# A change to a kernel

A Trainium2 kernel in raw Bass. Each change is traced through the code before it is run; then its result is given, and at the end why.

## The inputs

From the reference program:

~~~python
kernel_name = 'mk_seq_preln_d2_jaxref_r4_27be50'
~~~

The reference program's inputs, by name, type and shape:

~~~text
L0_attn_x: float32 [2, 2048, 256]
L0_attn_Wq: float32 [256, 256]
L0_attn_Wk: float32 [256, 256]
L0_attn_Wv: float32 [256, 256]
L0_attn_Wo: float32 [256, 256]
L0_attn_gw: float32 [1, 16]
L0_attn_sw: float32 [1, 16]
L0_ffn_w1: float32 [256, 1024]
L0_ffn_b1: float32 [1024]
L0_ffn_w2: float32 [1024, 256]
L0_ffn_b2: float32 [256]
L1_attn_Wq: float32 [256, 128]
L1_attn_Wk: float32 [256, 128]
L1_attn_Wv: float32 [256, 256]
L1_attn_gk_w1: float32 [256, 16]
L1_attn_gk_w2: float32 [16, 128]
L1_attn_gk_b2: float32 [128]
L1_attn_Wg: float32 [256, 256]
L1_attn_g_norm_w: float32 [64]
L1_attn_Wo: float32 [256, 256]
L1_ffn_router_weight: float32 [8, 256]
L1_ffn_correction_bias: float32 [8]
L1_ffn_w_gate: float32 [8, 256, 128]
L1_ffn_w_up: float32 [8, 256, 128]
L1_ffn_w_down: float32 [8, 128, 256]
L1_ffn_sw_gate: float32 [256, 128]
L1_ffn_sw_up: float32 [256, 128]
L1_ffn_sw_down: float32 [128, 256]
~~~

## The kernel

This version passes the check below. Parts that the changes do not touch are left out, as marked.

~~~python
import concourse.bass as bass
from concourse import mybir
from contextlib import ExitStack
P = 128
B, L, D = 2, 2048, 256
UT = 512
NT = UT // P
NU = B * L // UT
KT = D // P
F1 = 1024
NF = F1 // P
H0, D0 = 16, 16
HH = P // D0
H1, DK, DV = 4, 32, 64
NE, IE = 8, 128
EPS = 1e-5
GCLIP = 1e-6
LOG_GCLIP = -13.815510557964274
GATE_NORM = 16.0
SPREAD = 43.0
def layout(parts):
    at, out = 0, {}
    for name, cols in parts:
        out[name] = at
        at += cols
    return out, at
W1, W1_COLS = layout([("k", KT * D), ("gate", P), ("v", KT * D), ("q", KT * D), ("o", KT * D),
                      ("w1", KT * F1), ("w2", NF * D)])
W2, W2_COLS = layout([("router", KT * NE)]
                     + [(f"{n}{e}", KT * IE) for e in range(NE + 1) for n in ("wg", "wu", "wd")])
WG, WG_COLS = layout([("q", KT * 128), ("k", KT * 128), ("vg", KT * 512), ("w1", KT * 16), ("o", KT * D)])
SM, SM_COLS = layout([("swbd", P), ("gkw2", P), ("ident", P), ("causal", P), ("bd16", P), ("bd32", D),
                      ("hm16", HH), ("hm32", H1), ("tri", NE * NE), ("sel", NE), ("b1", NF), ("gkb", 1),
                      ("gnw", DV), ("b2", D), ("cbias", NE)])
PIECE = 1024
def pieces(cols):
    return [(a, min(PIECE, cols - a)) for a in range(0, cols, PIECE)]
def _l0_uses():
    out = ["K0", "Z0", "K1", "Z1", "R0", "V0", "R1", "V1"]
    for hf in range(2):
        out += [f"Q{hf}", f"KT{hf}", f"dS{hf}"] + [f"A{hf}{c}{g}" for c in range(NT) for g in range(2)]
    return out + ["xT0", "xT1", "W0", "W1"]
USES = {
# ... lines 44 to 49 left out
RING = {"l0": 2, "l1": 2, "ffn": 3, "moe": 3}
for _s, _u in USES.items():
    assert len(_u) % RING[_s] == 0
def build(nc, x, wm1, wm2, wg, small, scratch, out):
    f32, f32r = mybir.dt.float32, mybir.dt.float32r
    ALU = mybir.AluOpType
    ACT = mybir.ActivationFunctionType
    AX = mybir.AxisListType
    ctx = ExitStack()
    with ctx:
        def sb(name, shape, dt=f32):
            return ctx.enter_context(nc.sbuf_tensor(name, shape, dt))
        sems = {}
        def S(name):
            if name not in sems:
                sems[name] = ctx.enter_context(nc.semaphore(name))
            return sems[name]
        START_AT_ONE = ["free_A0", "free_A1", "free_B0", "free_B1", "free_B2", "accB_free", "ffn_hl", "ffn_dn",
                        "sto0", "sto1"]
        def at(name, n):
            return n + 1 if name in START_AT_ONE else n
        def wait(eng, name, n):
            if not (isinstance(n, int) and n <= 0):
                eng.wait_ge(S(name), at(name, n))
        MCOLS = max(W1_COLS, W2_COLS)
# ... lines 75 to 81 left out
        zeros = sb("zeros", [P, 1])
# ... lines 83 to 90 left out
        qp = sb("qp", [P, UT])
        qx = sb("qx", [P, 2, 4, P])
        VX = 4 * (P + D0)
        vx = sb("vx", [P, 2, VX + 64])
        vtok = sb("vtok", [P, NT, D])
# ... lines 96 to 119 left out
        psA = [ctx.enter_context(nc.psum_tensor(f"psA{i}", [P, UT], f32)) for i in range(2)]
        accA = ctx.enter_context(nc.psum_tensor("accA", [P, UT], f32))
        psB = [ctx.enter_context(nc.psum_tensor(f"psB{i}", [P, UT], f32)) for i in range(3)]
        accB = [ctx.enter_context(nc.psum_tensor(f"accB{i}", [P, UT], f32)) for i in range(2)]
        def col(name, n, rows=P):
            return sm[0:rows, SM[name]:SM[name] + n]
# ... lines 126 to 143 left out
            def claim(self, eng):
                wait(eng, self.free, self.n)
            def filled(self, eng):
                eng.wait_ge(S(self.full), self.n + 1)
            def emptied(self, eng):
                eng.wait_ge(S(self.free), at(self.free, self.n + 1))
        STREAM = {"l0": "a", "l1": "a", "ffn": "b", "moe": "b"}
        LAST_XT = {"l0": "Q1", "ffn": f"h{NF - 1}", "l1": "k", "moe": "u8"}
        def seq(kind, u):
            return (NU if kind in ("l1", "moe") else 0) + u
        def xt_unused(eng, kind, u):
            if kind == "ffn":
                wait(eng, "ffn_dn", u * NF)
            elif isinstance(u, int) and u == 0:
                if kind in ("l1", "moe"):
                    k = "l0" if kind == "l1" else "ffn"
                    Use(k, NU - 1, LAST_XT[k]).filled(eng)
            else:
                Use(kind, u - 1, LAST_XT[kind]).filled(eng)
        def bc(ap, axis, shape):
            return ap.unsqueeze(axis).to_broadcast(shape)
        def flat(ap):
            return ap.rearrange("p a b -> p (a b)")
        def mm3(pe, psum, wh, wl, xh, xl, first, last):
            pe.matmul(psum, wh, xh, start=first, stop=False, skip_group_check=True)
            pe.matmul(psum, wh, xl, start=False, stop=False, skip_group_check=True)
            return pe.matmul(psum, wl, xh, start=False, stop=last, skip_group_check=True)
        def proj(pe, psum, t, wh, wl, at, stride, m):
            for k in range(KT):
                c = at + k * stride
                last = mm3(pe, psum, wh[:, c:c + m], wl[:, c:c + m], ln[t]["h"][:, k, :], ln[t]["l"][:, k, :],
                           k == 0, k == KT - 1)
            return last
        def ln_dve(dve, kind, u, xsrc):
# ... lines 178 to 183 left out
            dve.tensor_tensor(df[:, :], st[:, :, 1], st[:, :, 4], ALU.subtract).then_inc(S(f"df_{t}"), 1)
            dve.tensor_tensor(mv[:, :, 0], st[:, :, 1], st[:, :, 4], ALU.add).then_inc(S(f"sm_{t}"), 1)
            dve.tensor_tensor(mv[:, :, 1], st[:, :, 2], st[:, :, 5], ALU.add).then_inc(S(f"m2_{t}"), 1)
            dve.wait_ge(S(f"df_{t}"), n * 2 + 1)
            dve.tensor_tensor(df[:, :], df[:, :], df[:, :], ALU.mult).then_inc(S(f"df_{t}"), 1)
            dve.wait_ge(S(f"sm_{t}"), n * 2 + 1)
            dve.tensor_scalar(mv[:, :, 0], mv[:, :, 0], 0.5, None, ALU.mult).then_inc(S(f"sm_{t}"), 1)
            dve.wait_ge(S(f"m2_{t}"), n + 1)
            dve.wait_ge(S(f"df_{t}"), n * 2 + 2)
            dve.scalar_tensor_tensor(out=mv[:, :, 1], in0=df[:, :], scalar=D / 4.0, in1=mv[:, :, 1], op0=ALU.mult,
                                     op1=ALU.add).then_inc(S(f"mv_{t}"), 1)
        def norm_dve(dve, kind, u, xsrc):
            t, n = STREAM[kind], seq(kind, u)
# ... lines 197 to 199 left out
            for j in range(NT):
# ... lines 201 to 205 left out
                dve.tensor_scalar(d["xn"][:, j % 2, :], xsrc[:, j, :], d["mv"][:, j, 0:1], d["rs"][:, j:j + 1],
                                  ALU.subtract, ALU.mult).then_inc(S(f"xn_{t}"), 1)
        def ln_act(act, kind, u):
            t, n = STREAM[kind], seq(kind, u)
            d = ln[t]
            act.wait_ge(S(f"mv_{t}"), n + 1)
            act.activation(d["rs"][:, :], d["mv"][:, :, 1], ACT.Ln, bias=cst[:, 0:1], scale=1.0 / D).then_inc(S(f"lv_{t}"), 1)
            act.wait_ge(S(f"lv_{t}"), n + 1)
            act.activation(d["rs"][:, :], d["rs"][:, :], ACT.Exp, scale=-0.5).then_inc(S(f"rs_{t}"), 1)
        def xt_names(kind):
            if kind == "ffn":
                return [(f"xT{h}{f}", f, 2 * h, 2) for h in range(2) for f in range(KT)]
            return [(f"xT{f}", f, 0, NT) for f in range(KT)]
# ... lines 219 to 235 left out
        def xt_act(act, kind, u):
            t = STREAM[kind]
            xt_unused(act, kind, u)
            for name, f, j0, nj in xt_names(kind):
                use = Use(kind, u, name)
                use.filled(act)
                act.activation(ln[t]["h"][:, f, j0 * P:(j0 + nj) * P], use.ps[:, 0:nj * P], ACT.Copy)\
                   .then_inc(S(f"xh_{kind}"), 1)
        def xt_dve(dve, kind, u):
            t = STREAM[kind]
            names = xt_names(kind)
            for i, (name, f, j0, nj) in enumerate(names):
                use = Use(kind, u, name)
                dve.wait_ge(S(f"xh_{kind}"), u * len(names) + i + 1)
                dve.tensor_tensor(ln[t]["l"][:, f, j0 * P:(j0 + nj) * P], use.ps[:, 0:nj * P],
                                  ln[t]["h"][:, f, j0 * P:(j0 + nj) * P], ALU.subtract).then_inc(S(use.free), 1)
        def xt_ready(pe, kind, u):
            for name, *_ in xt_names(kind):
                Use(kind, u, name).emptied(pe)
        def wo_pe(pe, kind, u, wh, wl, at):
            for i in range(2):
                use = Use(kind, u, f"W{i}")
                use.claim(pe)
                for jj in range(2):
                    j = 2 * i + jj
                    for k in range(KT):
                        last = mm3(pe, use.ps[:, jj * D:(jj + 1) * D], oh[:, k, j * P:(j + 1) * P],
                                   ol[:, k, j * P:(j + 1) * P], wh[:, at + k * D:at + (k + 1) * D],
                                   wl[:, at + k * D:at + (k + 1) * D], jj == 0 and k == 0, jj == 1 and k == KT - 1)
                last.then_inc(S(use.full), 1)
        def wo_dve(dve, kind, U):
            u, p, q = U
            wait(dve, f"sto{p}", 16 * (q + (NU // 2 if kind == "l1" else 0)))
            for i in range(2):
                use = Use(kind, u, f"W{i}")
                use.filled(dve)
                dve.tensor_tensor(flat(x1[:, p, 2 * i:2 * i + 2, :]), flat(x0[:, p, 2 * i:2 * i + 2, :]),
                                  use.ps[:, :], ALU.add).then_inc(S(use.free), 1)
        def x1_ready(eng, kind, u):
            for i in range(2):
                Use(kind, u, f"W{i}").emptied(eng)
        def n0(u, hf, c, g):
            return u * 16 + hf * 8 + c * 2 + g
        def l0_pe(pe, U, s):
            u, p, q = U
            if s == 1:
                xt_pe(pe, "l0", u)
            elif s in (2, 3):
                hf = s - 2
                if s == 2:
                    xt_ready(pe, "l0", u)
                    if isinstance(u, int) and u == 0:
                        pe.wait_ge(S("w_lo"), L0_PIECES)
                use = Use("l0", u, f"K{hf}")
                use.claim(pe)
                proj(pe, use.ps[:, :], "a", mh, ml, W1["k"] + hf * P, D, P).then_inc(S(use.full), 1)
                use = Use("l0", u, f"Z{hf}")
                use.claim(pe)
                c = W1["gate"]
                mm3(pe, use.ps[:, :], mh[:, c:c + P], ml[:, c:c + P], ln["a"]["h"][:, hf, :],
                    ln["a"]["l"][:, hf, :], True, True).then_inc(S(use.full), 1)
            elif s in (4, 5):
                hf = s - 4
                use = Use("l0", u, f"R{hf}")
                use.claim(pe)
                Use("l0", u, f"K{hf}").emptied(pe)
                pe.matmul(use.ps[:, :], col("swbd", P), kf[:, hf, :], start=True, stop=True)\
                  .then_inc(S(use.full), 1)
                use = Use("l0", u, f"V{hf}")
                use.claim(pe)
                for i in range(2):
                    j = 2 * hf + i
                    for k in range(KT):
                        c = W1["v"] + k * D
                        last = mm3(pe, use.ps[:, i * D:(i + 1) * D], ln["a"]["h"][:, k, j * P:(j + 1) * P],
                                   ln["a"]["l"][:, k, j * P:(j + 1) * P], mh[:, c:c + D], ml[:, c:c + D],
                                   i == 0 and k == 0, i == 1 and k == KT - 1)
                last.then_inc(S(use.full), 1)
            elif s in (6, 12):
                hf = (s - 6) // 6
                use = Use("l0", u, f"Q{hf}")
                use.claim(pe)
                proj(pe, use.ps[:, :], "a", mh, ml, W1["q"] + hf * P, D, P).then_inc(S(use.full), 1)
                if hf == 1:
                    l0_out(pe, U, 0, NT - 1)
            elif s in (7, 13):
                hf = (s - 7) // 6
                use = Use("l0", u, f"KT{hf}")
                use.claim(pe)
                pe.wait_ge(S("l0_kw"), u * 2 + hf + 1)
                for c in range(NT):
                    last = pe.transpose(use.ps[:, c * P:(c + 1) * P], kf[:, hf, c * P:(c + 1) * P], ident)
                last.then_inc(S(use.full), 1)
            elif s in (8, 14):
                hf = (s - 8) // 6
                use = Use("l0", u, f"dS{hf}")
                use.claim(pe)
                Use("l0", u, f"KT{hf}").emptied(pe)
# ... lines 334 to 347 left out
        def l0_scores(pe, U, hf, c):
            u = U[0]
            for g in range(2):
                use = Use("l0", u, f"A{hf}{c}{g}")
                use.claim(pe)
                pe.wait_ge(S("l0_qx"), n0(u, hf, c, g) + 1)
                pe.matmul(use.ps[:, :], kf[:, hf, c * P:(c + 1) * P], flat(qx[:, g, :, :]), start=True,
                          stop=True).then_inc(S(use.full), 1)
        def l0_out(pe, U, hf, c):
            u, p, q = U
            o = accA[:, c * P:(c + 1) * P]
            if c == 0:
                wait(pe, "l0_ol", u * 2 + hf)
                state = st0[:, p, hf, :]
            else:
                pe.wait_ge(S("l0_sx"), u * 6 + hf * 3 + c)
                state = sx[:, c - 1, :]
            pe.matmul(o, state, qp[:, c * P:(c + 1) * P], start=c == 0, stop=False,
                      skip_group_check=True).then_inc(S("l0_inter"), 1)
            for g in range(2):
                m = n0(u, hf, c, g)
                pe.wait_ge(S("l0_vx"), m + 1)
                Use("l0", u, f"A{hf}{c}{g}").emptied(pe)
                for h in range(4):
                    last = pe.matmul(o, vx[:, g, h * P:(h + 1) * P], am[:, (2 * c + g) % 4, h * P:(h + 1) * P],
                                     start=False, stop=c == NT - 1 and g == 1 and h == 3, skip_group_check=True)
                last.then_inc(S("l0_av"), 1)
        def l0_act(act, U, s):
            u, p, q = U
# ... lines 377 to 412 left out
            elif s in (13, 18):
                hf = 0 if s == 13 else 1
                act.wait_ge(S("l0_av"), n0(u, hf, NT - 1, 1) + 1)
                if not (isinstance(u, int) and u == 0):
                    Use("l0", u - 1, "W1").filled(act)
                act.activation(oh[:, hf, :], accA[:, :], ACT.Copy).then_inc(S("l0_oh"), 1)
        def l0_dve(dve, U, s):
# ... lines 420 to 426 left out
            elif s in (2, 3):
                hf = s - 2
                use = Use("l0", u, f"Z{hf}")
                use.filled(dve)
                dve.tensor_scalar(t1[:, hf, :], use.ps[:, :], LOG_GCLIP, None, ALU.max).then_inc(S(use.free), 1)
            elif s in (4, 5):
                hf = s - 4
                m = u * 2 + hf + 1
                dve.wait_ge(S("l0_nlg"), m)
                dve.tensor_tensor_scan(t1[:, hf, :], t1[:, hf, :], zeros[:, 0:1].to_broadcast([P, UT]),
                                       cum[:, p, hf:hf + 1], ALU.add, ALU.add).then_inc(S("l0_cum"), 1)
                use = Use("l0", u, f"R{hf}")
                use.filled(dve)
                dve.wait_ge(S("l0_er"), m)
                dve.tensor_tensor(kf[:, hf, :], kf[:, hf, :], use.ps[:, :], ALU.mult).then_inc(S(use.free), 1)
                dve.wait_ge(S("l0_cum"), m)
                dve.tensor_copy(cum[:, p, hf:hf + 1], t1[:, hf, UT - 1:UT]).then_inc(S("l0_car"), 1)
# ... lines 444 to 446 left out
            elif s in (6, 12):
                hf = (s - 6) // 6
                m = u * 2 + hf + 1
                if hf == 0:
                    for h in range(2):
                        dve.wait_ge(S("l0_lg"), m + h)
                        dve.tensor_tensor(t3[:, h, :], t3[:, h, :], t1[:, h, :], ALU.add).then_inc(S("l0_sum"), 1)
                    for h in range(2):
                        dve.wait_ge(S("l0_ew"), m + h)
                        dve.tensor_tensor(kf[:, h, :], kf[:, h, :], t3[:, h, :], ALU.mult).then_inc(S("l0_kw"), 1)
                use = Use("l0", u, f"Q{hf}")
                use.filled(dve)
                wait(dve, "l0_inter", u * 8 + hf * 4)
                dve.wait_ge(S("l0_gc"), m)
                dve.scalar_tensor_tensor(out=qp[:, :], in0=gg[:, hf, :], scalar=GCLIP, in1=use.ps[:, :],
                                         op0=ALU.add, op1=ALU.mult).then_inc(S(use.free), 1)
            elif s in (7, 13):
                hf = (s - 7) // 6
# ... lines 465 to 469 left out
            elif s in (8, 14):
# ... lines 471 to 473 left out
                use.filled(dve)
                wait(dve, "l0_inter", u * 8 + hf * 4)
                dve.tensor_tensor(dst[:, :].rearrange("p (c e) -> p c e", c=NT),
                                  use.ps[:, :].rearrange("p (c e) -> p c e", c=NT),
                                  bc(col("bd16", P), 1, [P, NT, P]), ALU.mult).then_inc(S(use.free), 1)
                use.emptied(dve)
                dve.tensor_tensor(sx[:, 0, :], st0[:, p, hf, :], dst[:, 0:P], ALU.add).then_inc(S("l0_sx"), 1)
                for c in range(1, NT - 1):
                    dve.wait_ge(S("l0_sx"), m + c)
# ... lines 483 to 496 left out
                wo_dve(dve, "l0", U)
        def l0_mask(dve, U, hf, c):
            u = U[0]
            for g in range(2):
                use = Use("l0", u, f"A{hf}{c}{g}")
                use.filled(dve)
                wait(dve, "l0_av", n0(u, hf, c, g) - 3)
                dve.tensor_tensor(am[:, (2 * c + g) % 4, :].rearrange("p (h t) -> p h t", h=4),
                                  use.ps[:, :].rearrange("p (h t) -> p h t", h=4),
                                  bc(causal, 1, [P, 4, P]), ALU.mult).then_inc(S(use.free), 1)
        def l0_low(dve, U, hf):
            dve.wait_ge(S("l0_oh"), U[0] * 2 + hf + 1)
            dve.tensor_tensor(ol[:, hf, :], accA[:, :], oh[:, hf, :], ALU.subtract).then_inc(S("l0_ol"), 1)
        def l0_pool(pool, U, s):
            u, p, q = U
            if s not in (7, 8, 9, 10, 13, 14, 15, 16):
                return
            hf, c = (s - 7) // 6, (s - 7) % 6
            for g in range(2):
                m = n0(u, hf, c, g)
                Use("l0", u, f"Q{hf}").emptied(pool)
                if c == 0:
                    if not (isinstance(u, int) and u == 0 and hf == 0):
                        Use("l0", u - 1 if hf == 0 else u, f"A{1 - hf}{NT - 1}{g}").filled(pool)
                else:
                    Use("l0", u, f"A{hf}{c - 1}{g}").filled(pool)
                h0 = 4 * g
                pool.tensor_tensor(qx[:, g, :, :], bc(qp[:, c * P:(c + 1) * P], 1, [P, 4, P]),
                                   bc(col("hm16", HH)[:, h0:h0 + 4], 2, [P, 4, P]), ALU.mult)\
                    .then_inc(S("l0_qx"), 1)
            for g in range(2):
                m = n0(u, hf, c, g)
                Use("l0", u, f"V{c // 2}").emptied(pool)
                wait(pool, "l0_av", m - 1)
                d = vx[:, g, g * 64:g * 64 + VX].rearrange("p (h x) -> p h x", x=P + D0)[:, :, 0:D0]
                at = hf * P + g * 64
                v = vtok[:, c, at:at + 64].rearrange("p (h e) -> p h e", e=D0)
                pool.tensor_tensor(d, v, bc(zeros[:, 0:1], 2, [P, 4, D0]), ALU.add).then_inc(S("l0_vx"), 1)
        def ffn_pe(pe, U, s):
            u, p, q = U
            if s == 1:
                xt_pe(pe, "ffn", u)
            elif s >= 2:
                j = s - 2
                if j == 0:
                    xt_ready(pe, "ffn", u)
                    if isinstance(u, int) and u == 0:
                        pe.wait_ge(S("w_lo"), M1_PIECES)
                if j < NF:
                    use = Use("ffn", u, f"h{j}")
                    use.claim(pe)
                    proj(pe, use.ps[:, :], "b", mh, ml, W1["w1"] + j * P, F1, P).then_inc(S(use.full), 1)
                if j >= 2:
                    i = j - 2
                    pe.wait_ge(S("ffn_hl"), at("ffn_hl", u * NF + i + 1))
                    down_pe(pe, "ffn", u, i, NF, W1["w2"] + i * D, "ffn_dn")
        def down_pe(pe, kind, u, i, n, at, done):
            if i == 0:
                wait(pe, "accB_free", seq(kind, u) * 2)
            for j in range(NT):
                last = mm3(pe, accB[j // 2][:, (j % 2) * D:(j % 2 + 1) * D], hh[:, i % 2, j * P:(j + 1) * P],
                           hl[:, i % 2, j * P:(j + 1) * P], mh[:, at:at + D], ml[:, at:at + D],
                           i == 0 and j % 2 == 0, i == n - 1 and j % 2 == 1)
            last.then_inc(S(done), 1)
        def ffn_act(act, U, s):
# ... lines 562 to 566 left out
            elif s - 2 < NF:
                j = s - 2
                use = Use("ffn", u, f"h{j}")
                use.filled(act)
                wait(act, "ffn_hl", u * NF + max(j - 1, 0))
                act.activation(hfull[:, j % 2, :], use.ps[:, :], ACT.Gelu, bias=col("b1", NF)[:, j:j + 1])\
                   .then_inc(S(use.free), 1)
        def ffn_dve(dve, U, s):
# ... lines 575 to 581 left out
            elif s - 2 < NF:
                j = s - 2
                Use("ffn", u, f"h{j}").emptied(dve)
                wait(dve, "ffn_dn", u * NF + max(j - 1, 0))
                dve.tensor_copy(hh[:, j % 2, :], hfull[:, j % 2, :]).then_inc(S("ffn_hh"), 1)
                dve.wait_ge(S("ffn_hh"), u * NF + j + 1)
                dve.tensor_tensor(hl[:, j % 2, :], hfull[:, j % 2, :], hh[:, j % 2, :], ALU.subtract)\
                   .then_inc(S("ffn_hl"), 1)
            elif s == 11:
                dve.wait_ge(S("ffn_xb"), u + 1)
                dve.wait_ge(S("ffn_dn"), at("ffn_dn", u * NF + NF))
                resid_dve(dve, U)
        def resid_dve(dve, U):
            p = U[1]
            for i in range(2):
                x = flat(x1[:, p, 2 * i:2 * i + 2, :])
                dve.tensor_tensor(x, x, accB[i][:, :], ALU.add).then_inc(S("accB_free"), 1)
        def ffn_pool(pool, U, s):
            u, p, q = U
            if s == 1:
                pool.wait_ge(S("xn_b"), seq("ffn", u) * NT + NT)
                pool.tensor_tensor(x1[:, p, :, :], x1[:, p, :, :], bc(col("b2", D), 1, [P, NT, D]), ALU.add)\
                    .then_inc(S("ffn_xb"), 1)
        def l1_pe(pe, U, s):
# ... lines 606 to 608 left out
            elif s == 2:
                xt_ready(pe, "l1", u)
                if isinstance(u, int) and u == 0:
                    pe.wait_ge(S("w_lo"), M1_PIECES + G_PIECES)
                use = Use("l1", u, "low")
                use.claim(pe)
                proj(pe, use.ps[0:16, :], "a", gh, gl, WG["w1"], 16, 16).then_inc(S(use.full), 1)
                l1_vg(pe, U, 0)
            elif s == 3:
# ... lines 618 to 630 left out
            elif s == 7:
                wait(pe, "l1_acc", u * 3)
                Use("l1", u, "k").emptied(pe)
                for c in range(NT):
# ... lines 635 to 669 left out
        def l1_vg(pe, U, c):
            use = Use("l1", U[0], f"vg{c}")
            use.claim(pe)
            for k in range(KT):
                w = WG["vg"] + k * 512
                last = mm3(pe, use.ps[:, :], ln["a"]["h"][:, k, c * P:(c + 1) * P],
                           ln["a"]["l"][:, k, c * P:(c + 1) * P], gh[:, w:w + 512], gl[:, w:w + 512],
                           k == 0, k == KT - 1)
            last.then_inc(S(use.full), 1)
# ... lines 679 to 692 left out
        def l1_act(act, U, s):
# ... lines 694 to 703 left out
            elif s == 3:
                use = Use("l1", u, "zg")
                use.filled(act)
                act.activation(t1[:, 0, :], use.ps[:, :], ACT.Abs, bias=col("gkb", 1)).then_inc(S("l1_ab"), 1)
                act.activation(t2[:, 0, :], use.ps[:, :], ACT.Relu, bias=ngkb[:, 0:1], scale=-1.0)\
                   .then_inc(S(use.free), 1)
                act.wait_ge(S("l1_ab"), u + 1)
                act.activation(t1[:, 0, :], t1[:, 0, :], ACT.Exp, scale=-1.0).then_inc(S("l1_ea"), 1)
                act.wait_ge(S("l1_ea"), u + 1)
                act.activation(t1[:, 0, :], t1[:, 0, :], ACT.Ln, bias=1.0).then_inc(S("l1_la"), 1)
                l1_gate_act(act, U, 1)
            elif s == 4:
                act.wait_ge(S("l1_dm"), u + 1)
                act.activation(dec[:, :], dmid[:, :], ACT.Exp, scale=1.0 / GATE_NORM).then_inc(S("l1_dec"), 1)
                act.wait_ge(S("l1_ex"), u + 1)
                act.activation(t1[:, 0, :], t2[:, 0, :], ACT.Exp, scale=-1.0 / GATE_NORM).then_inc(S("l1_eq"), 1)
                act.activation(t3[:, 0, :], t2[:, 0, :], ACT.Exp, scale=1.0 / GATE_NORM).then_inc(S("l1_ek"), 1)
                l1_gate_act(act, U, 2)
            elif s == 5:
                l1_gate_act(act, U, 3)
            elif s in (10, 12):
                i = (s - 10) // 2
                m = u * 2 + i + 1
                act.wait_ge(S("l1_o"), u * NT + 2 * i + 2)
                act.activation(kf[:, 1, :], accA[:, :], ACT.Square).then_inc(S("l1_sq"), 1)
                act.wait_ge(S("l1_ss"), m)
                act.activation(rr[:, i, :], ss[:, i, :], ACT.Ln, scale=1.0 / DV, bias=cst[:, 0:1])\
                   .then_inc(S("l1_ls"), 1)
                act.wait_ge(S("l1_ls"), m)
                act.activation(rr[:, i, :], rr[:, i, :], ACT.Exp, scale=-0.5).then_inc(S("l1_rr"), 1)
            elif s == 13:
                if isinstance(u, int) and u == 0:
                    Use("l0", NU - 1, "W1").filled(act)
                else:
                    Use("l1", u - 1, "W1").filled(act)
                for f in range(KT):
                    use = Use("l1", u, f"oT{f}")
                    use.filled(act)
                    act.activation(oh[:, f, :], use.ps[:, :], ACT.Copy).then_inc(S("l1_oh"), 1)
        def l1_gate_act(act, U, c):
            u = U[0]
            m = u * NT + c + 1
            use = Use("l1", u, f"vg{c}")
            use.filled(act)
            act.activation(vtok[:, c, :], use.ps[:, 0:D], ACT.Copy).then_inc(S("l1_v"), 1)
            act.activation(gate1[:, c, :], use.ps[:, D:2 * D], ACT.Exp, scale=-1.0).then_inc(S("l1_g1"), 1)
            act.wait_ge(S("l1_g1"), m)
            act.activation(gate1[:, c, :], gate1[:, c, :], ACT.Ln, bias=1.0).then_inc(S("l1_g2"), 1)
            act.wait_ge(S("l1_g2"), m)
            act.activation(gate1[:, c, :], gate1[:, c, :], ACT.Exp, scale=-1.0).then_inc(S("l1_g3"), 1)
        def l1_gate_dve(dve, U, c):
            u = U[0]
            use = Use("l1", u, f"vg{c}")
            dve.wait_ge(S("l1_g3"), u * NT + c + 1)
            dve.tensor_tensor(gate1[:, c, :], gate1[:, c, :], use.ps[:, D:2 * D], ALU.mult)\
               .then_inc(S(use.free), 1)
        def l1_dve(dve, U, s):
            u, p, q = U
            if s == 0:
                dve.wait_ge(S(f"ld{p}"), 16 * (q + 1 + NU // 2))
                ln_dve(dve, "l1", u, x0[:, p])
            elif s == 1:
# ... lines 766 to 769 left out
            elif s == 3:
                dve.wait_ge(S("l1_la"), u + 1)
                Use("l1", u, "zg").emptied(dve)
                dve.tensor_tensor(t1[:, 0, :], t1[:, 0, :], t2[:, 0, :], ALU.add).then_inc(S("l1_nl"), 1)
                dve.wait_ge(S("l1_nl"), u + 1)
                dve.tensor_tensor_scan(t1[:, 0, :], t1[:, 0, :], zeros[:, 0:1].to_broadcast([P, UT]), 0.0,
                                       ALU.add, ALU.add).then_inc(S("l1_cum"), 1)
                dve.wait_ge(S("l1_cum"), u + 1)
                dve.tensor_copy(mid[:, p, 1:NT + 1], t1[:, 0, :].rearrange("p (c t) -> p c t", c=NT)[:, :, P // 2 - 1])\
# ... lines 779 to 782 left out
                dve.tensor_tensor(t2[:, 0, :].rearrange("p (c t) -> p c t", c=NT),
                                  t1[:, 0, :].rearrange("p (c t) -> p c t", c=NT),
                                  bc(mid[:, p, 1:NT + 1], 2, [P, NT, P]), ALU.subtract).then_inc(S("l1_rel"), 1)
                dve.wait_ge(S("l1_dm"), u + 1)
                dve.tensor_tensor(mid[:, p, 0:1], mid[:, p, NT:NT + 1], t1[:, 0, UT - 1:UT], ALU.subtract)\
# ... lines 788 to 794 left out
            elif s == 6:
# ... lines 796 to 798 left out
                dve.scalar_tensor_tensor(out=qp[:, :], in0=use.ps[:, :], scalar=DK ** -0.5, in1=t1[:, 0, :],
                                         op0=ALU.mult, op1=ALU.mult).then_inc(S(use.free), 1)
                use = Use("l1", u, "k")
                use.filled(dve)
                dve.wait_ge(S("l1_ek"), u + 1)
                dve.tensor_tensor(kf[:, 0, :], use.ps[:, :], t3[:, 0, :], ALU.mult).then_inc(S(use.free), 1)
            elif s == 7:
                dve.wait_ge(S("l1_kt"), u + 1)
                dve.tensor_copy(flat(ktok[:, :, :]), accA[:, :]).then_inc(S("l1_acc"), 1)
                dve.wait_ge(S("l1_dec"), u + 1)
                wait(dve, "l1_st", u * 8)
                l1_decay(dve, U, 0)
            elif 8 <= s <= 12:
                c = s - 8
                if c in (1, 2):
                    use = Use("l1", u, f"dS{c - 1}")
                    use.filled(dve)
                    wait(dve, "l1_st", u * 8 + 1 if c == 1 else u * 8 + 5)
                    dve.tensor_tensor(dst[:, :].rearrange("p (c e) -> p c e", c=2),
                                      use.ps[:, :].rearrange("p (c e) -> p c e", c=2),
                                      bc(col("bd32", D), 1, [P, 2, D]), ALU.mult).then_inc(S(use.free), 1)
                    use.emptied(dve)
                    for i in range(2):
# ... lines 822 to 853 left out
        def l1_decay(dve, U, c):
            dve.tensor_scalar(sd[:, c, :], st1[:, U[1], :], dec[:, c:c + 1], None, ALU.mult)\
               .then_inc(S("l1_st"), 1)
# ... lines 857 to 879 left out
        def l1_gated(pool, U, i):
            u = U[0]
            pool.wait_ge(S("l1_acc"), u * 3 + 2 + i)
            pool.wait_ge(S("l1_gw"), u * NT + 2 * i + 2)
            pool.tensor_tensor(t3[:, i, :], t3[:, i, :], gg[:, i, :], ALU.mult).then_inc(S("l1_on"), 1)
# ... lines 885 to 956 left out
        ROUTE = 16
        def route_dve(dve, u):
            k = [0]
            def link(ins):
                k[0] += 1
                ins.then_inc(S("moe_rt"), 1)
                dve.wait_ge(S("moe_rt"), u * ROUTE + k[0])
# ... lines 964 to 987 left out
            assert k[0] == ROUTE
            dve.tensor_reduce(dn[:, 0, :], cw[:, :, :], axis=AX.X, op=ALU.add).then_inc(S("moe_ds"), 1)
            dve.wait_ge(S("moe_ds"), u * 2 + 1)
            dve.tensor_scalar(dn[:, 1, :], dn[:, 0, :], 1e-20, None, ALU.add).then_inc(S("moe_ds"), 1)
            dve.wait_ge(S("moe_ds"), u * 2 + 2)
            dve.reciprocal(dn[:, 0, :], dn[:, 1, :]).then_inc(S("moe_rd"), 1)
# ... lines 994 to 1001 left out
        def moe_dve(dve, U, s):
# ... lines 1003 to 1016 left out
            elif 4 <= s <= 12:
                e = s - 4
                n = u * (NE + 1) + e
                h = hfull[:, e % 2, :]
                wait(dve, "moe_hl", n - min(e, 1))
                if isinstance(u, int) and u == 0 and e < 2:
                    dve.wait_ge(S("ffn_hl"), at("ffn_hl", NU * NF))
                use = Use("moe", u, f"g{e}")
                dve.wait_ge(S("moe_sg"), n + 1)
                dve.tensor_tensor(h, sg[:, e % 2, :], use.ps[:, :], ALU.mult).then_inc(S(use.free), 1)
                use.emptied(dve)
                use = Use("moe", u, f"u{e}")
                use.filled(dve)
                if e < NE:
                    dve.tensor_tensor(sg[:, e % 2, :], h, use.ps[:, :], ALU.mult).then_inc(S(use.free), 1)
                    use.emptied(dve)
                    use = Use("moe", u, f"c{e}")
                    use.filled(dve)
                    dve.tensor_tensor(h, sg[:, e % 2, :], use.ps[:, :], ALU.mult).then_inc(S(use.free), 1)
                else:
                    dve.tensor_tensor(h, h, use.ps[:, :], ALU.mult).then_inc(S(use.free), 1)
            elif s == 15:
                dve.wait_ge(S("moe_dn"), u * (NE + 1) + NE + 1)
                resid_dve(dve, U)
        def moe_h_ready(eng, u, e):
            Use("moe", u, f"c{e}" if e < NE else f"u{e}").emptied(eng)
        def moe_pool(pool, U, s):
            u, p, q = U
            if 5 <= s <= 13:
                e = s - 5
                n = u * (NE + 1) + e
                pool.wait_ge(S("moe_hh"), n + 1)
                pool.tensor_tensor(hl[:, e % 2, :], hfull[:, e % 2, :], hh[:, e % 2, :], ALU.subtract)\
                    .then_inc(S("moe_hl"), 1)
        N_STEPS = {"l0": 20, "ffn": 12, "l1": 15, "moe": 16}
        ORDER = {
            "l0": "a2 b0 a3 b1 a4 a5 a6 b2 b3 b4 a7 a8 b5 a9 b6 a10 a11 b7 a12 a13 b8 a14 b9 a15 a16 b10 c0 a17 a18 "
                  "c1 b11 a19",
            "l1": "a2 b0 b1 a3 b2 a4 a5 b3 a6 b4 a7 b5 a8 b6 a9 b7 a10 b8 a11 b9 a12 c0 b10 a13 c1 b11 a14 "
                  "b12 b13 b14 b15",
        }
        def beside(a, ua, b, ub, uc):
            units = {"a": (a, ua), "b": (b, ub), "c": (a, uc)}
            return [(*units[x_[0]], int(x_[1:])) for x_ in ORDER[a].split() if units[x_[0]][1] is not None]
        def unit(u):
            return (u, u % 2, u // 2)
        def program(eng, fns, prep, edge):
            def run(steps):
                for kind, U, s in steps:
                    fns[kind](eng, U, s)
            def phase(a, b, after):
                edge(a, "start", None)
                for n, (kind, U, s) in enumerate([(a, unit(0), 0), (a, unit(0), 1)]
                                                 + beside(a, unit(0), b, None, unit(1))):
                    for i in after.get(n, ()):
                        prep(i)
                    fns[kind](eng, U, s)
                with eng.Fori(0, (NU - 2) // 2) as i:
                    for r in range(2):
                        edge(a, "round", (2 * i + r, r, i))
                        run(beside(a, (2 * i + r + 1, 1 - r, i + r), b, (2 * i + r, r, i), (2 * i + r + 2, r, i + 1)))
                        edge(b, "stored", (2 * i + r, r, i))
                run(beside(a, unit(NU - 1), b, unit(NU - 2), None))
                edge(b, "stored", unit(NU - 2))
                edge(b, "tables", None)
                run([(b, unit(NU - 1), s) for s in range(N_STEPS[b])])
                edge(b, "stored", unit(NU - 1))
            phase("l0", "ffn", {2: range(L0_PIECES)}
                  | {8 + i: [L0_PIECES + i] for i in range(M1_PIECES - L0_PIECES + G_PIECES)})
            phase("l1", "moe", {2 + i: [M2_AT + i] for i in range(M2_PIECES)})
        PIECES = [(wm1, mh, ml, a, n) for a, n in pieces(W1_COLS)] + [(wg, gh, gl, a, n) for a, n in pieces(WG_COLS)] \
            + [(wm2, mh, ml, a, n) for a, n in pieces(W2_COLS)]
        M1_PIECES, G_PIECES, M2_PIECES = (len(pieces(c)) for c in (W1_COLS, WG_COLS, W2_COLS))
        M2_AT = M1_PIECES + G_PIECES
        L0_PIECES = -(-W1["w1"] // PIECE)
        N_INIT = 8
        def nothing(*_):
            pass
        block = ctx.enter_context(nc.Block())
        @block.sync
        def _(sp):
            def load(src, U, wait_on=None):
                u, p, q = U
                sp.dma_start(x0[:, p, :, :], src[bass.ds(u, 1)].rearrange("a p j d -> p (a j) d"))\
                  .then_inc(S(f"ld{p}"), 16)
            def piece(i):
                if i >= 2:
                    sp.wait_ge(S("w_lo"), i - 1)
                src, _, _, a, n = PIECES[i]
                sp.dma_start(stage[:, i % 2, 0:n], src[:, a:a + n]).then_inc(S(f"w_ld{i % 2}"), 16)
            def edge(kind, what, U):
                if what == "start" and kind == "l1":
                    for p in range(2):
                        sp.wait_ge(S(f"sto{p}"), at(f"sto{p}", 16 * (NU // 2)))
                        load(scratch, unit(p))
                elif what == "round":
                    u, p, q = U
                    x1_ready(sp, kind, u)
                    load(x if kind == "l0" else scratch, (u + 2, p, q))
                elif what == "stored":
                    u, p, q = U
                    sp.wait_ge(S("accB_free"), at("accB_free", seq(kind, u) * 2 + 2))
                    dst_ = scratch if kind == "ffn" else out
                    sp.dma_start(dst_[bass.ds(u, 1)].rearrange("a p j d -> p (a j) d"), x1[:, p, :, :])\
                      .then_inc(S(f"sto{p}"), 16)
            sp.dma_start(sm[:, :], small).then_inc(S("ld_sm"), 16)
            load(x, unit(0))
            load(x, unit(1))
            steps = {k: nothing for k in N_STEPS}
            program(sp, steps, piece, edge)
            for p in range(2):
                sp.wait_ge(S(f"sto{p}"), at(f"sto{p}", 16 * NU))
        @block.gpsimd
        def _(pool):
            for t in (st0, cum, st1, mid, zeros, vx):
                pool.memset(t[tuple(slice(None) for _ in t.shape)], 0.0).then_inc(S("init"), 1)
            pool.memset(cst[:, 0:1], EPS).then_inc(S("init"), 1)
            pool.memset(cst[:, 1:2], GCLIP).then_inc(S("init"), 1)
            for i, name in enumerate(START_AT_ONE):
                pool.memset(cst[:, i + 2:i + 3], 0.0).then_inc(S(name), 1)
            pool.wait_ge(S("init"), N_INIT)
            pool.wait_ge(S("ld_sm"), 16)
            program(pool, {"l0": l0_pool, "ffn": ffn_pool, "l1": l1_pool, "moe": moe_pool}, nothing, nothing)
        @block.scalar
        def _(act):
            act.wait_ge(S("ld_sm"), 16)
            act.wait_ge(S("init"), N_INIT)
            act.activation(ngkb[:, :], col("gkb", 1), ACT.Copy, scale=-1.0).then_inc(S("ngkb"), 1)
            act.wait_ge(S("ngkb"), 1)
            def split_high(i):
                act.wait_ge(S(f"w_ld{i % 2}"), 16 * (i // 2 + 1))
                if i == M2_AT:
                    act.wait_ge(S("ffn_dn"), at("ffn_dn", NU * NF))
                    Use("l0", NU - 1, "W1").filled(act)
                _, hi, lo, a, n = PIECES[i]
                act.activation(hi[:, a:a + n], stage[:, i % 2, 0:n], ACT.Copy).then_inc(S("w_hi"), 1)
            def edge(kind, what, U):
                if what == "start" or what == "tables" and kind == "ffn":
                    act.preload_act_table_set("natural_log_exp_and_others")
            program(act, {"l0": l0_act, "ffn": ffn_act, "l1": l1_act, "moe": moe_act}, split_high, edge)
        @block.vector
        def _(dve):
            dve.wait_ge(S("init"), N_INIT)
            dve.wait_ge(S("ld_sm"), 16)
            dve.tensor_copy(selr[:, :], col("sel", NE, 16)).then_inc(S("selr"), 1)
            def split_low(i):
                _, hi, lo, a, n = PIECES[i]
                dve.wait_ge(S("w_hi"), i + 1)
                dve.tensor_tensor(lo[:, a:a + n], stage[:, i % 2, 0:n], hi[:, a:a + n], ALU.subtract)\
                   .then_inc(S("w_lo"), 1)
            program(dve, {"l0": l0_dve, "ffn": ffn_dve, "l1": l1_dve, "moe": moe_dve}, split_low, nothing)
        @block.tensor
        def _(pe):
            pe.wait_ge(S("ld_sm"), 16)
            pe.wait_ge(S("selr"), 1)
            program(pe, {"l0": l0_pe, "ffn": ffn_pe, "l1": l1_pe, "moe": moe_pe}, nothing, nothing)
def kernel(**inputs):
# ... lines 1174 to 1178 left out
    def ktiles(w):
        k, n = w.shape
        return w.reshape(k // P, P, n).transpose(1, 0, 2).reshape(P, -1)
    def pack(cols, at, parts):
        out = np.zeros((P, cols), f32)
        for name, w in parts.items():
            out[0:w.shape[0], at[name]:at[name] + w.shape[1]] = w
        return out
    def block_diag(row):
        out = np.zeros((HH, D0, HH, D0), f32)
        for h in range(HH):
            out[h, :, h, :] = row.reshape(D0, 1)
        return out.reshape(P, P)
# ... lines 1192 to 1194 left out
        "w1": ktiles(a["L0_ffn_w1"]), "w2": ktiles(a["L0_ffn_w2"])})
# ... lines 1196 to 1203 left out
                            "w1": ktiles(a["L1_attn_gk_w1"]), "o": ktiles(a["L1_attn_Wo"])})
# ... lines 1205 to 1224 left out
    args = [nc.dram_tensor(f"in_{k}", v.shape, dt, kind="ExternalInput").ap() for k, v in arrays.items()]
    scratch = nc.dram_tensor("between", (NU, P, NT, D), dt, kind="Internal").ap()
    out = nc.dram_tensor("out", (NU, P, NT, D), dt, kind="ExternalOutput").ap()
# ... lines 1228 to 1232 left out
~~~

## The check

Each version is built for the chip and then run in the instruction-level simulator with its race detector on. The run must end, and the outputs must be finite and agree with the reference within bounds. A version can fail by a data race, a semaphore race, a deadlock, NaN or inf, wrong values, a read of memory that it has not written, or a refusal by the build. The simulator fills memory that was never written with NaN and refuses most reads of bytes that still belong to an earlier tile.

## Change 1, to the kernel above

~~~diff
--- before.py
+++ after.py
@@ -285,7 +285,7 @@
                 if s == 2:
                     xt_ready(pe, "l0", u)
                     if isinstance(u, int) and u == 0:
-                        pe.wait_ge(S("w_lo"), L0_PIECES)
+                        pe.wait_ge(S("w_lo"), pieces_to(W1["v"]))
                 use = Use("l0", u, f"K{hf}")
                 use.claim(pe)
                 proj(pe, use.ps[:, :], "a", mh, ml, W1["k"] + hf * P, D, P).then_inc(S(use.full), 1)
@@ -303,6 +303,8 @@
                   .then_inc(S(use.full), 1)
                 use = Use("l0", u, f"V{hf}")
                 use.claim(pe)
+                if isinstance(u, int) and u == 0:
+                    pe.wait_ge(S("w_lo"), pieces_to(W1["q"]))
                 for i in range(2):
                     j = 2 * hf + i
                     for k in range(KT):
@@ -315,6 +317,8 @@
                 hf = (s - 6) // 6
                 use = Use("l0", u, f"Q{hf}")
                 use.claim(pe)
+                if isinstance(u, int) and u == 0:
+                    pe.wait_ge(S("w_lo"), pieces_to(W1["w1"]))
                 proj(pe, use.ps[:, :], "a", mh, ml, W1["q"] + hf * P, D, P).then_inc(S(use.full), 1)
                 if hf == 1:
                     l0_out(pe, U, 0, NT - 1)
@@ -509,29 +513,27 @@
             dve.tensor_tensor(ol[:, hf, :], accA[:, :], oh[:, hf, :], ALU.subtract).then_inc(S("l0_ol"), 1)
         def l0_pool(pool, U, s):
             u, p, q = U
-            if s not in (7, 8, 9, 10, 13, 14, 15, 16):
+            if s < 7 or s == 12 or s > 17:
                 return
             hf, c = (s - 7) // 6, (s - 7) % 6
-            for g in range(2):
-                m = n0(u, hf, c, g)
-                Use("l0", u, f"Q{hf}").emptied(pool)
-                if c == 0:
-                    if not (isinstance(u, int) and u == 0 and hf == 0):
+            if c < NT:
+                for g in range(2):
+                    Use("l0", u, f"Q{hf}").emptied(pool)
+                    if c > 0:
+                        Use("l0", u, f"A{hf}{c - 1}{g}").filled(pool)
+                    elif not (isinstance(u, int) and u == 0 and hf == 0):
                         Use("l0", u - 1 if hf == 0 else u, f"A{1 - hf}{NT - 1}{g}").filled(pool)
-                else:
-                    Use("l0", u, f"A{hf}{c - 1}{g}").filled(pool)
-                h0 = 4 * g
-                pool.tensor_tensor(qx[:, g, :, :], bc(qp[:, c * P:(c + 1) * P], 1, [P, 4, P]),
-                                   bc(col("hm16", HH)[:, h0:h0 + 4], 2, [P, 4, P]), ALU.mult)\
-                    .then_inc(S("l0_qx"), 1)
-            for g in range(2):
-                m = n0(u, hf, c, g)
-                Use("l0", u, f"V{c // 2}").emptied(pool)
-                wait(pool, "l0_av", m - 1)
-                d = vx[:, g, g * 64:g * 64 + VX].rearrange("p (h x) -> p h x", x=P + D0)[:, :, 0:D0]
-                at = hf * P + g * 64
-                v = vtok[:, c, at:at + 64].rearrange("p (h e) -> p h e", e=D0)
-                pool.tensor_tensor(d, v, bc(zeros[:, 0:1], 2, [P, 4, D0]), ALU.add).then_inc(S("l0_vx"), 1)
+                    pool.tensor_tensor(qx[:, g, :, :], bc(qp[:, c * P:(c + 1) * P], 1, [P, 4, P]),
+                                       bc(col("hm16", HH)[:, 4 * g:4 * g + 4], 2, [P, 4, P]), ALU.mult)\
+                        .then_inc(S("l0_qx"), 1)
+            if c > 0:
+                for g in range(2):
+                    Use("l0", u, f"V{(c - 1) // 2}").emptied(pool)
+                    wait(pool, "l0_av", n0(u, hf, c - 1, g) - 1)
+                    d = vx[:, g, g * 64:g * 64 + VX].rearrange("p (h x) -> p h x", x=P + D0)[:, :, 0:D0]
+                    at_ = hf * P + g * 64
+                    v = vtok[:, c - 1, at_:at_ + 64].rearrange("p (h e) -> p h e", e=D0)
+                    pool.tensor_tensor(d, v, bc(zeros[:, 0:1], 2, [P, 4, D0]), ALU.add).then_inc(S("l0_vx"), 1)
         def ffn_pe(pe, U, s):
             u, p, q = U
             if s == 1:
@@ -722,6 +724,8 @@
             elif s == 5:
                 l1_gate_act(act, U, 3)
             elif s in (10, 12):
+                if s == 10 and isinstance(u, int) and u == 0:
+                    act.preload_act_table_set("natural_log_exp_and_others")
                 i = (s - 10) // 2
                 m = u * 2 + i + 1
                 act.wait_ge(S("l1_o"), u * NT + 2 * i + 2)
@@ -1050,27 +1054,25 @@
                     .then_inc(S("moe_hl"), 1)
         N_STEPS = {"l0": 20, "ffn": 12, "l1": 15, "moe": 16}
         ORDER = {
-            "l0": "a2 b0 a3 b1 a4 a5 a6 b2 b3 b4 a7 a8 b5 a9 b6 a10 a11 b7 a12 a13 b8 a14 b9 a15 a16 b10 c0 a17 a18 "
+            "l0": "a2 b0 a3 a4 b1 a5 a6 b2 b3 b4 a7 a8 b5 a9 b6 a10 a11 b7 a12 a13 b8 a14 b9 c0 a15 a16 b10 a17 a18 "
                   "c1 b11 a19",
-            "l1": "a2 b0 b1 a3 b2 a4 a5 b3 a6 b4 a7 b5 a8 b6 a9 b7 a10 b8 a11 b9 a12 c0 b10 a13 c1 b11 a14 "
-                  "b12 b13 b14 b15",
+            "l1": "a2 b0 a3 a4 b1 a5 b2 a6 a7 a8 b3 b4 a9 b5 a10 b6 a11 b7 a12 b8 c0 b9 b10 a13 b11 c1 b12 b13 a14 "
+                  "b14 b15",
+            "turn": "a0 b0 a1 b1 a2 a3 a4 a5 b2 b3 a6 b4 a7 b5 a8 b6 a9 b7 b8 b9 c0 a10 b10 a11 b11 a12 a13 c1 a14",
         }
-        def beside(a, ua, b, ub, uc):
+        def beside(a, ua, b, ub, uc, order=None):
             units = {"a": (a, ua), "b": (b, ub), "c": (a, uc)}
-            return [(*units[x_[0]], int(x_[1:])) for x_ in ORDER[a].split() if units[x_[0]][1] is not None]
+            return [(*units[x_[0]], int(x_[1:])) for x_ in ORDER[order or a].split()
+                    if units[x_[0]][1] is not None]
         def unit(u):
             return (u, u % 2, u // 2)
         def program(eng, fns, prep, edge):
-            def run(steps):
-                for kind, U, s in steps:
-                    fns[kind](eng, U, s)
-            def phase(a, b, after):
-                edge(a, "start", None)
-                for n, (kind, U, s) in enumerate([(a, unit(0), 0), (a, unit(0), 1)]
-                                                 + beside(a, unit(0), b, None, unit(1))):
-                    for i in after.get(n, ()):
+            def run(steps, preps={}):
+                for n, (kind, U, s) in enumerate(steps):
+                    for i in preps.get(n, ()):
                         prep(i)
                     fns[kind](eng, U, s)
+            def rounds(a, b):
                 with eng.Fori(0, (NU - 2) // 2) as i:
                     for r in range(2):
                         edge(a, "round", (2 * i + r, r, i))
@@ -1078,17 +1080,28 @@
                         edge(b, "stored", (2 * i + r, r, i))
                 run(beside(a, unit(NU - 1), b, unit(NU - 2), None))
                 edge(b, "stored", unit(NU - 2))
-                edge(b, "tables", None)
-                run([(b, unit(NU - 1), s) for s in range(N_STEPS[b])])
-                edge(b, "stored", unit(NU - 1))
-            phase("l0", "ffn", {2: range(L0_PIECES)}
-                  | {8 + i: [L0_PIECES + i] for i in range(M1_PIECES - L0_PIECES + G_PIECES)})
-            phase("l1", "moe", {2 + i: [M2_AT + i] for i in range(M2_PIECES)})
+            edge("l0", "start", None)
+            run([("l0", unit(0), 0), ("l0", unit(0), 1)] + beside("l0", unit(0), "ffn", None, unit(1)),
+                {2 + i: [i] for i in range(M2_AT)})
+            rounds("l0", "ffn")
+            edge("l1", "start", None)
+            steps = beside("l1", unit(0), "ffn", unit(NU - 1), unit(1), "turn")
+            kinds = [(x_[0], x_[2]) for x_ in steps]
+            after_w1, after_w2 = kinds.index(("ffn", 9)) + 1, kinds.index(("ffn", 11)) + 1
+            run(steps, {kinds.index(("ffn", 1)): [M2_AT], kinds.index(("ffn", 1)) + 1: [M2_AT + 1],
+                        after_w1: [M2_AT + 2], after_w1 + 1: [M2_AT + 3], after_w2: [M2_AT + 4],
+                        after_w2 + 1: [M2_AT + 5], after_w2 + 2: [M2_AT + 6]})
+            edge("ffn", "stored", unit(NU - 1))
+            rounds("l1", "moe")
+            run([("moe", unit(NU - 1), s) for s in range(N_STEPS["moe"])])
+            edge("moe", "stored", unit(NU - 1))
+        def pieces_to(c):
+            return -(-c // PIECE)
         PIECES = [(wm1, mh, ml, a, n) for a, n in pieces(W1_COLS)] + [(wg, gh, gl, a, n) for a, n in pieces(WG_COLS)] \
             + [(wm2, mh, ml, a, n) for a, n in pieces(W2_COLS)]
         M1_PIECES, G_PIECES, M2_PIECES = (len(pieces(c)) for c in (W1_COLS, WG_COLS, W2_COLS))
         M2_AT = M1_PIECES + G_PIECES
-        L0_PIECES = -(-W1["w1"] // PIECE)
+        assert M2_PIECES == 7 and 2 * PIECE <= W1["w1"] and 4 * PIECE <= W1["w2"]
         N_INIT = 8
         def nothing(*_):
             pass
@@ -1119,8 +1132,8 @@
                     dst_ = scratch if kind == "ffn" else out
                     sp.dma_start(dst_[bass.ds(u, 1)].rearrange("a p j d -> p (a j) d"), x1[:, p, :, :])\
                       .then_inc(S(f"sto{p}"), 16)
+            load(x, unit(0))
             sp.dma_start(sm[:, :], small).then_inc(S("ld_sm"), 16)
-            load(x, unit(0))
             load(x, unit(1))
             steps = {k: nothing for k in N_STEPS}
             program(sp, steps, piece, edge)
@@ -1146,12 +1159,15 @@
             def split_high(i):
                 act.wait_ge(S(f"w_ld{i % 2}"), 16 * (i // 2 + 1))
                 if i == M2_AT:
+                    Use("l0", NU - 1, "W1").filled(act)
+                elif i == M2_AT + 2:
+                    Use("ffn", NU - 1, f"h{NF - 1}").filled(act)
+                elif i == M2_AT + 4:
                     act.wait_ge(S("ffn_dn"), at("ffn_dn", NU * NF))
-                    Use("l0", NU - 1, "W1").filled(act)
                 _, hi, lo, a, n = PIECES[i]
                 act.activation(hi[:, a:a + n], stage[:, i % 2, 0:n], ACT.Copy).then_inc(S("w_hi"), 1)
             def edge(kind, what, U):
-                if what == "start" or what == "tables" and kind == "ffn":
+                if what == "start":
                     act.preload_act_table_set("natural_log_exp_and_others")
             program(act, {"l0": l0_act, "ffn": ffn_act, "l1": l1_act, "moe": moe_act}, split_high, edge)
         @block.vector
~~~

### Trace

1. The hunks in order:
   - `l0_pe`: the single `w_lo` wait for `L0_PIECES` becomes three waits, `pieces_to(W1["v"])`, `pieces_to(W1["q"])` and `pieces_to(W1["w1"])`, all over `mh`/`ml`.
   - `l0_pool`: the `vx` build moves one step behind the `qx` build. Touches `qx`, `vx`, `vtok`, `l0_qx`, `l0_vx`.
   - `l1_act`: a table preload is added at s == 10, u == 0.
   - `ORDER`: new orders for l0 and l1, and a new list "turn".
   - `program`: `phase` is split up. The last ffn unit runs beside the first l1 unit, with the W2 pieces at chosen indices.
   - Constants: `L0_PIECES` goes, `pieces_to` and an assert come.
   - SP: `load(x, unit(0))` goes ahead of the `small` DMA.
   - `split_high`: the two waits before W2 pieces become three, each before a piece of its own. The "tables" edge goes.

2. Layout in numbers. W1: k at 0, gate 512, v 640, q 1152, o 1664, w1 2176, w2 4224, total 6272, which is 7 pieces. WG totals 2080, 3 pieces. W2 totals 16 + 9·768 = 6928, 7 pieces. `M2_AT` = 10. The assert needs 7 == 7, 2048 <= 2176 and 4096 <= 4224; it holds. `pieces_to` is defined after `program` as text, but it is called only from the engine blocks, so the name exists by then.

3. Can l0 read weights not yet split? The waits are for 1, 2 and 3 pieces. Piece 1 covers columns 0..1023, so k and gate (up to 640) are in. Two pieces reach 2048 against v's end at 1152. Three reach 3072 against q's and o's end at 2176. Each wait stands before its first reader. o is read by `wo_pe` after the wait for 3.

4. Can these waits deadlock? Preps are `{2 + i: [i]}`: piece 0 before a2, piece 1 before a3, piece 2 before a4, on Scalar, Vector and SP alike. PE in a4 needs 2 pieces and a6 needs 3. Vector issues `split_low(0..2)` by the start of a4. SP's piece 2 waits `w_lo` >= 1, which a2's prep supplies. The stage ring stays two deep. Nothing waits backwards.

5. Pool steps: s = 7 gives c = 0 and `qx` only; s = 8, 9, 10 give `qx` c = 1..3 and `vx` c = 0..2; s = 11 gives c = 4, so `vx` of c = 3; s = 12 returns; 13..17 repeat for hf = 1. Count per half: 8 increments of `l0_qx` and 8 of `l0_vx`, as `n0` expects. The V use is `(c - 1) // 2`, matching the token block. `wait(pool, "l0_av", n0(u, hf, c - 1, g) - 1)` guards the same `vx[:, g]` slot: for c-1 = 1, g = 0 it needs 1, the first reader of slot 0.

6. Does pool order hang l0? `qx` of c needs `A{hf}{c-1}{g}` filled, a scores matmul that needs only the previous `qx`. `l0_out` of c-1 then waits `l0_vx`, issued right after. For c = 3, PE takes `l0_out(pe, U, 0, NT - 1)` in s = 12, and Pool builds that `vx` in s = 11. No cycle on the printed lines. The guard that keeps `vtok` from the next unit's write is in left-out `l0_act` lines.

7. W2 pieces over live W1 weights. "turn" places b1 at index 3, b9 at 19, b11 at 24, of 29. Preps: 10 at 3, 11 at 4, 12 at 20, 13 at 21, 14 to 16 at 25 to 27. Pieces 10 and 11 write columns 0..2047, below w1 at 2176; `Use("l0", NU - 1, "W1").filled(act)` puts all l0 weight reads before them. Pieces 12 and 13 write 2048..4095 after `Use("ffn", NU - 1, f"h{NF - 1}").filled(act)`, so the w1 reads are done, and w2 starts at 4224. Piece 14 waits `ffn_dn` for all 64. Vector's `ml` writes follow `w_hi`. These areas are closed.

8. The reordering of stores. The new sequence on SP is: `rounds("l0", "ffn")`, `edge("l1", "start", None)`, `run(steps, ...)`, and only then `edge("ffn", "stored", unit(NU - 1))`. Formerly the l1 start edge came after the stored edge of unit NU-1. Does anything in the start edge need that store?

9. The SP edge is untouched by the diff: `for p in range(2): sp.wait_ge(S(f"sto{p}"), at(f"sto{p}", 16 * (NU // 2)))` and then `load(scratch, unit(p))`. NU = 2·2048/512 = 8, so NU // 2 = 4, and `at` adds 1 because sto0 and sto1 are in `START_AT_ONE`. Each p needs 65.

10. Count the increments. Pool gives each 1 at the start. Inside `Fori(0, 3)` the stores cover u = 0..5; after the loop comes `edge(b, "stored", unit(NU - 2))`, u = 6. So sto0 has u = 0, 2, 4, 6: 1 + 64 = 65, and the p = 0 wait passes. sto1 has u = 1, 3, 5: 1 + 48 = 49. The wait is for 65. The missing 16 belong to u = 7, p = 1.

11. Can another queue add them? The only printed DMA with `.then_inc(S(f"sto{p}"), 16)` is in SP's "stored" branch, and every such call runs in SP's program order. The u = 7 call stands after `run(steps, ...)`, behind the wait. Could the wait be passed because other engines go on? No: SP is blocked in its own stream, and an engine follows its own program counter, as the Trainium skill's architecture page states of separate instruction streams.

12. What the rest does meanwhile. Scalar reaches prep 10 at index 3, `split_high(10)`, which waits `w_ld0` >= 16·6 = 96. SP's pieces 0, 2, 4, 6, 8 gave 80; piece 10 is issued inside `run(steps, ...)` on SP, after the stuck wait. So Scalar stops, then Vector on `w_hi` >= 11. The l1 unit 1 data in x0 never arrives either. The stop is the same on every schedule.

13. Remaining places, briefly. The SP swap of the `small` and x loads keeps separate semaphores, `ld_sm` and `ld{p}`. The table preload at l1 s == 10 brings in no new data operand. The l1 and turn orders keep each unit's steps ascending; their inner waits partly lie in left-out `l1_pe`, `l1_pool` and `moe_*` lines.

14. Weighing: l0, its pieces and the W2 overwrites hold on the printed lines. The certain fault is SP waiting for sto1 >= 65 while holding 49, with the missing store behind that wait in its own program. The forecast is a deadlock at the turn from layer 0 to layer 1, before any output is finished.

Verdict before the run: it deadlocks (chance of passing: 3 in 100).

### Result

The version deadlocked.

~~~text
DeadlockException: Deadlock detected!
simulate(): machine quiescent with 19 timeline(s) still parked — deadlock:
  Core 0: SP waits for an instruction of its own.
  The program has branches, so an instruction said to be still to come may never run.
  Core 0: SP is stuck at I-135 (DMACopy, ke
~~~

## Trying a fix

Steps 9 to 12 found it. The message, cut off at "ke", parks SP for an increment of its own: sto1 is awaited at 65 and holds 49, the store of u = 7 standing behind. I-135 is not tied to a printed line.

~~~diff
--- before.py
+++ after.py
@@ -1121,5 +1121,6 @@
                 if what == "start" and kind == "l1":
                     for p in range(2):
-                        sp.wait_ge(S(f"sto{p}"), at(f"sto{p}", 16 * (NU // 2)))
+                        sp.wait_ge(S(f"sto{p}"), at(f"sto{p}", 16 * (NU // 2 - p)))
+                        x1_ready(sp, "l0", NU - 2 + p)
                         load(scratch, unit(p))
                 elif what == "round":
~~~

The waits become 65 and 49, counts SP has already supplied. `x1_ready` restores protection of x0 against layer 0's last reads. Scratch unit 7 is stored before `wo_dve` of l1 unit 1 passes 65, and SP loads it only after that unit empties W. New risks are a ring count and a hidden fault: the turn and l1 orders rest partly on left-out lines, so an untested deadlock or race may show. The counts on printed lines favour a pass. Chance of passing: 77 in 100.

The patched version passed the check.

The run confirms that the start edge is passed and the turn completes; the patched version was not run on a chip. The patch cures the fault and keeps store 7 behind the turn. `x1_ready` for p = 0 adds nothing, since store 6 already follows that read of x0. Both loads still wait behind store 6. The argument for scratch unit 7 rests partly on left-out lines, since the call of `wo_dve` for l1 is not printed. "SP has already supplied" is loose: Pool gives 1 of each count. No hunk was tested alone.

## Why change 1 failed

A queue cannot meet a wait by an increment it issues later. The rule comes from the code's program order. In the earlier kernel `phase` ran the stored edge of unit NU-1 before the l1 start, so the same lines were satisfied. A chip would hang too (not run), as each engine has one instruction stream by the Trainium skill's architecture page.

The trace in hindsight. Steps 9 to 11 decided it, and they hold. Step 6's "needs only the previous `qx`" says too much: `l0_scores` also runs `use.claim(pe)`, so it waits for a free ring slot too. That Scalar gets to `split_high(10)` in step 12 rests partly on left-out `l1_act` lines, and step 6's `vtok` guard on left-out `l0_act` lines. The patched version leaves the moved `vx` build and the W2 piece waits unchanged, so its pass leaves those closures unopposed in the simulator.

To carry over. When a schedule change moves a semaphore increment later in one queue's program, or a wait earlier, recount every wait of that queue that now comes before the increment, separately for each semaphore.
